# A change to a kernel

A Trainium2 kernel in raw Bass. Each change is traced through the code before it is run; then its result is given, and at the end why.

## The inputs

The reference program's inputs, by name, type and shape:

~~~text
L0_attn_hidden_states: float32 [2, 2048, 256]
L0_attn_wq: float32 [256, 1024]
L0_attn_wk: float32 [256, 1024]
L0_attn_wv: float32 [256, 1024]
L0_attn_wo: float32 [1024, 256]
L0_attn_rel_bias: float32 [32, 16]
L0_ffn_gate_w: float32 [8, 256]
L0_ffn_gate_b: float32 [8]
L0_ffn_expert_w: float32 [8, 256, 256]
L0_ffn_expert_b: float32 [8, 256]
~~~

## The kernel

This version passes the check below. Parts that the changes do not touch are left out, as marked.

~~~python
import numpy as np
import concourse.bass as bass
from concourse import mybir
from contextlib import ExitStack
B, S, D = 2, 2048, 256
H, DK = 16, 64
PAIRS = H // 2
BUCKETS = 32
E = 8
KT = D // 128
TT = S // 128
QC = 512
CHUNKS = S // QC
QT = QC // 128
BAND = 3 * 128
EPS = 1e-5
M_UNIT = 256.0
STEPS = B * CHUNKS * TT
BUCKET_FROM = [0, 1, 2, 3, 4, 5, 6, 7, 8, 12, 16, 23, 32, 46, 64, 91]
MAX_ROW = 96
W_UNIT = 64.0
def key_tiles(c):
    near = [j for j in range(QT * c - 1, QT * c + QT + 1) if 0 <= j < TT]
    return [j for j in range(TT) if j not in near] + near
def band_span(c, j):
    lo, hi = max(128 * (j - 1), QC * c), min(128 * (j + 2), QC * (c + 1))
    return (lo - QC * c, hi - QC * c, lo - 128 * (j - 1)) if lo < hi else None
def pre_span(i, kc):
    lo, hi = max(128 * (i - 1), 512 * kc), min(128 * (i + 2), 512 * (kc + 1))
    return (lo - 512 * kc, hi - 512 * kc, lo - 128 * (i - 1)) if lo < hi else None
PIECES = QT * 2 * 4
PER_STEP = 3
LAST_PRE = (PIECES - 1) // PER_STEP
POOL_SUMS = LAST_PRE + 1
PSUM_P = POOL_SUMS - 1
PSUM_V = TT - POOL_SUMS - 1
RING = 4
SLOTS = B * CHUNKS
FILLS = 3 * 4
G_ALL = SLOTS * PAIRS
FF = E * KT
LN_STEPS = 2 * TT + 7
JOBS = {1: ("proj", 0), 3: ("den", 0), 5: ("proj", 1), 7: ("proj", 2), 10: ("y", 0), 11: ("y", 1), 12: ("max", 0), 14: ("proj", 3)}
DIVIDE_AT = 5
def jobs_of(g):
    out = []
    for s, (kind, n) in sorted(JOBS.items()):
        if kind == "proj":
            if g % CHUNKS == CHUNKS - 1:
                continue
            n += 4 * (g % CHUNKS)
        out.append((s, kind, n))
    return out
def pieces_of(s):
    return range(PER_STEP * s, min(PER_STEP * (s + 1), PIECES)) if s <= LAST_PRE else range(0)
# ... lines 56 to 69 left out
def layer(nc, x, w_pairs, wo, rel_bias, gate_wT, gate_b, expert_wT, expert_bT, onehot, rows, eye, out, w_scratch, t_scratch):
    f32, f16 = mybir.dt.float32, mybir.dt.float16
    ACT, ALU, AX = mybir.ActivationFunctionType, mybir.AluOpType, mybir.AxisListType
    ctx = ExitStack()
    with ctx:
        def sb(name, shape, dt):
            return ctx.enter_context(nc.sbuf_tensor(name, shape, dt))
        def pb(name, shape, dt):
            return ctx.enter_context(nc.psum_tensor(name, shape, dt))
        def sem(name):
            return ctx.enter_context(nc.semaphore(name))
# ... lines 81 to 85 left out
        prob = sb("prob", [128, RING, 2, QC], f32)
        accv = sb("accv", [128, 2, QC], f32)
        accp = sb("accp", [128, 2, QC], f32)
        o_raw = sb("o_raw", [128, QC], f32)
        rden = sb("rden", [128, QC], f32)
        o_n = sb("o_n", [128, QC], f32)
        t1 = sb("t1", [128, 2, BAND], f32)
        t2f = sb("t2f", [128, 2, BAND], f32)
        t2 = sb("t2", [128, 2, BAND], f16)
        w3 = sb("w3", [128, 3, KT, 128], f32)
        wh = sb("wh", [128, 3, KT, 128], f16)
        wl = sb("wl", [128, 3, KT, 128], f16)
        wo_s = sb("wo_s", [128, PAIRS + 1, D], f32)
        ident = sb("ident", [128, 128], f32)
        ident16 = sb("ident16", [128, 128], f16)
        ones = sb("ones", [128, 128], f32)
        mpart = sb("mpart", [128, 2, QT, 4], f32)
        mcol = sb("mcol", [128, 2 * QT], f32)
        mrow = sb("mrow", [2 * QT, 128], f16)
        rowc = sb("rowc", [96, 3, TT], f32)
# ... lines 106 to 121 left out
        def area(n, lo=0, hi=128):
            return qk[lo:hi, 2 * S * n:2 * S * (n + 1)]
        def by_query(n):
            return [area(n + b).rearrange("p (c h q) -> p c h q", c=CHUNKS, h=2) for b in range(B)]
        def by_key(n):
            return [area(n + b).rearrange("p (h s) -> p h s", h=2) for b in range(B)]
# ... lines 128 to 142 left out
        pre = pb("pre", [128, 2, 512], f32)
        po = pb("po", [128, 512], f32)
        pm = pb("pm", [128, 512], f32)
        consts_in = sem("consts_in")
        rel_in = sem("rel_in")
        set_pool = sem("set_pool")
# ... lines 149 to 163 left out
        t2_cast = sem("t2_cast")
        fill = sem("fill")
        hi_a = sem("hi_a")
        lo_v = sem("lo_v")
        v_a = sem("v_a")
        far_set = sem("far_set")
        q_dup = sem("q_dup")
        k_dup = sem("k_dup")
        pre_ready = sem("pre_ready")
        pre_used = sem("pre_used")
        m_col = sem("m_col")
# ... lines 175 to 177 left out
        st_ready = sem("st_ready")
# ... lines 179 to 181 left out
        o_out = sem("o_out")
        sum_v = sem("sum_v")
        sum_p = sem("sum_p")
        joined = sem("joined")
        den_ready = sem("den_ready")
        den_out = sem("den_out")
        divided = sem("divided")
        y_ready = sem("y_ready")
        y_add = sem("y_add")
        y_zero = sem("y_zero")
# ... lines 192 to 211 left out
        NBAND = sum(band_span(c, j) is not None for c in range(CHUNKS) for j in range(TT)) * B
        GROUPS = TT // 4
        def step_of(n):
            g, s = divmod(n % STEPS, TT)
            return g, s, key_tiles(g % CHUNKS)[s]
        def band_of(n):
            g, s, j = step_of(n)
            return band_span(g % CHUNKS, j)
        def sums_before(i, n, pool):
            g, s = divmod(n, TT)
            if pool:
                return (i * SLOTS + g + 1) * PSUM_P + max(s, 1)
            return (i * SLOTS + g + 1) * PSUM_V + max(s - POOL_SUMS, 1)
        @block.sync
        def _(sp):
# ... lines 227 to 233 left out
            sp.dma_start(far[64:96, 0, :], rel_bias[31:32, :].broadcast_to((32, H))).then_inc(rel_in, 16)
            sp.dma_start(far[64:96, 1, :], rel_bias[15:16, :].broadcast_to((32, H))).then_inc(rel_in, 16)
            sp.dma_start(w3[:, :, :, :].rearrange("p n k c -> p (n k c)"), w_pairs[0, :, :]).then_inc(w_in, 16)
            sp.dma_start(wo_s[:, 1:PAIRS + 1, :], wo.rearrange("(a p) n -> p a n", p=128)).then_inc(consts_in, 16)
            sp.dma_start(gwT[:, :, :], gate_wT.rearrange("(k p) e -> p k e", p=128)).then_inc(consts_in, 16)
            sp.dma_start(eb[:, :], expert_bT).then_inc(consts_in, 16)
            sp.dma_start(g1[0:1, 0, :], gate_b).then_inc(consts_in, 16)
            sp.wait_ge(dist_out, 2)
            sp.dma_start(w_scratch, by_dist).then_inc(scratch_out, 16)
# ... lines 243 to 250 left out
            def duplicates(count, b):
                sp.wait_ge(hi_a, count * 16 + 8)
                sp.dma_start(q2[b][0:64, :, :, :], q1[b][0:64, :, :, :]).then_inc(q_dup, 16)
                sp.wait_ge(hi_a, count * 16 + 16)
                sp.dma_start(k2[b][64:128, :, :], k1[b][0:64, :, :]).then_inc(k_dup, 16)
            def max_in(G, g):
                sp.wait_ge(m_row, G + 1)
                sp.dma_start(q1[g // CHUNKS][MAX_ROW:MAX_ROW + 1, g % CHUNKS, :, :].rearrange("p h (t q) -> p (h t) q", q=128),
                             mrow[:, :]).then_inc(m_in, 16)
            duplicates(0, 0)
            max_in(0, 0)
            with sp.Fori(0, PAIRS) as i:
# ... lines 263 to 266 left out
                sp.dma_start(w3[:, :, :, :].rearrange("p n k c -> p (n k c)"),
                             w_pairs[bass.ds(i + 1, 1), :, :].rearrange("a p n -> p (a n)")).then_inc(w_in, 16)
                sp.wait_ge(t2_cast, i + 1)
                sp.dma_start(t2f[:, :, :], t_scratch[1, bass.ds(2 * i + 2, 2), :, :].rearrange("h p u -> p h u")).then_inc(t2_in, 16)
                for g in range(SLOTS):
                    if g % CHUNKS == 2:
                        duplicates(i * B + g // CHUNKS + 1, 1 - g // CHUNKS)
                    max_in(i * SLOTS + g + 1, (g + 1) % SLOTS)
            sp.wait_ge(y_ready, 2 * (G_ALL + 1))
            sp.wait_ge(exp_done, STEPS * PAIRS + 3)
            sp.wait_ge(pv_done, STEPS * PAIRS + RING)
            sp.wait_ge(sum_v, (G_ALL + 1) * PSUM_V)
            sp.wait_ge(sum_p, (G_ALL + 1) * PSUM_P)
            sp.wait_ge(q_dup, 16 * (B * PAIRS + 1))
# ... lines 281 to 289 left out
        @block.gpsimd
        def _(pool):
            nc.gpsimd.memset(ones[:, :], 1.0).then_inc(set_pool, 1)
            nc.gpsimd.memset(wo_s[:, 0, :], 0.0).then_inc(set_pool, 1)
            nc.gpsimd.memset(accp[:, :, :], 1.0).then_inc(sum_p, PSUM_P)
            pool.nop().then_inc(divided, 1)
            def divide(G):
                pool.wait_ge(den_out, G + 1)
                pool.wait_ge(o_out, G + 1)
                pool.wait_ge(y_ready, 2 * G + 2)
                nc.gpsimd.tensor_tensor(o_n[:, :], o_raw[:, :], rden[:, :], ALU.mult).then_inc(divided, 1)
            with pool.Fori(0, PAIRS) as i:
                for n in range(STEPS):
                    g, s, _ = step_of(n)
                    G = i * SLOTS + g
                    if 1 <= s < POOL_SUMS:
                        pool.wait_ge(exp_done, i * STEPS + n + 3)
                        if s == 1:
                            pool.wait_ge(joined, G + 1)
                            a, d = prob[:, 0, :, :], prob[:, 1, :, :]
                        else:
                            pool.wait_ge(sum_p, (G + 1) * PSUM_P + s - 1)
                            a, d = accp[:, :, :], prob[:, s % RING, :, :]
                        nc.gpsimd.tensor_tensor(accp[:, :, :], a, d, ALU.add).then_inc(sum_p, 1)
                    if s == DIVIDE_AT:
                        divide(G)
            divide(G_ALL)
        @block.tensor
        def _(pe):
            def transposes(k):
                for g in range(GROUPS):
                    n = k * GROUPS + g
                    pe.wait_ge(xn_ready, n + 1)
                    if n >= 2:
                        pe.wait_ge(xh_a, KT * (n - 1))
                        pe.wait_ge(xl_v, KT * (n - 1))
                    for a in range(KT):
                        for t in range(4):
                            last = nc.tensor.transpose(st[:, 2 * (g % 2) + a, 128 * t:128 * t + 128],
                                                       xn[:, g % 2, D * t + 128 * a:D * t + 128 * a + 128], ident[:, :])
                    last.then_inc(tr_ready, 1)
            def project(b, f, bank):
# ... lines 332 to 336 left out
                else:
                    for t in range(4):
                        at = S * b + 128 * (4 * (f - 8) + t)
                        terms = [(t_[:, k, at:at + 128], w[:, 2, k, :]) for k in range(KT) for w, t_ in ((wh, xh), (wl, xh), (wh, xl))]
                        for n, (t_, w) in enumerate(terms):
                            last = nc.tensor.matmul(bank[:, 128 * t:128 * t + 128], t_, w, start=(n == 0), stop=(n == len(terms) - 1))
                last.then_inc(fill, 1)
            def scores(i, n):
                g, s, j = step_of(n)
                b, c = divmod(g, CHUNKS)
                G = i * SLOTS + n // TT
                if s == 0:
                    pe.wait_ge(m_in, (G + 1) * 16)
                    if c == 0:
                        P = i * B + n // (CHUNKS * TT)
                        pe.wait_ge(q_dup, P * 16 + 16)
                        pe.wait_ge(k_dup, P * 16 + 16)
                        pe.wait_ge(lo_v, P * 16 + 16)
                pe.wait_ge(exp_done, i * STEPS + n + 1)
                for h in range(2):
                    o = st[:, 2 * (n % 2) + h, :]
                    nc.tensor.matmul(o, k1[b][0:MAX_ROW + 1, h, 128 * j:128 * j + 128], q1[b][0:MAX_ROW + 1, c, h, :],
                                     start=True, stop=False)
                    last = nc.tensor.matmul(o, k2[b][:, h, 128 * j:128 * j + 128], q2[b][:, c, h, :], start=False, stop=True)
                last.then_inc(st_ready, 1)
            def piece(G, g, u):
                b, c = divmod(g, CHUNKS)
                t, h, kc = u // 8, u // 4 % 2, u % 4
                pe.wait_ge(pre_used, G * PIECES + u + 1)
                o = pre[:, u % 2, :]
                span = pre_span(QT * c + t, kc)
                last = nc.tensor.matmul(o, q1[b][0:MAX_ROW, c, h, 128 * t:128 * t + 128],
                                        k1[b][0:MAX_ROW, h, 512 * kc:512 * kc + 512], start=True, stop=span is None)
                if span:
                    lo, hi, at = span
                    last = nc.tensor.matmul(o[:, lo:hi], ident16[:, :], t2[:, h, at:at + hi - lo], start=False, stop=True)
                last.then_inc(pre_ready, 1)
            def maxima(G):
                pe.wait_ge(m_col, G + 1)
                nc.tensor.transpose(pm[0:2 * QT, 0:128], mcol[:, :], ident[:, :]).then_inc(m_tr, 1)
            def values(i, n):
                g, s, j = step_of(n)
                pe.wait_ge(exp_done, i * STEPS + n + 3)
                if s == 0:
                    pe.wait_ge(o_out, i * SLOTS + g + 1)
                    if g % CHUNKS == 0:
                        pe.wait_ge(v_a, (i * B + g // CHUNKS) * 4 + 4)
                for h in range(2):
                    last = nc.tensor.matmul(po[64 * h:64 * h + 64, :], v[:, g // CHUNKS, j, 64 * h:64 * h + 64],
                                            prob[:, n % RING, h, :], start=(s == 0), stop=(s == TT - 1))
                last.then_inc(pv_done, 1)
            def denominators(G):
                pe.wait_ge(joined, G + 1)
                for h in range(2):
                    last = nc.tensor.matmul(pm[64 * h:64 * h + 64, :], ones[:, 0:64], accv[:, h, :], start=True, stop=True)
                last.then_inc(den_ready, 1)
            def output(G, n, hp1):
                pe.wait_ge(divided, G + 2)
                for t in range(2):
                    last = nc.tensor.matmul(pm[:, D * t:D * t + D], o_n[:, 128 * (2 * n + t):128 * (2 * n + t) + 128],
                                            wo_s[:, bass.ds(hp1, 1), :].rearrange("p a d -> p (a d)"), start=True, stop=True)
                last.then_inc(y_ready, 1)
            def bank_left(i, g, job):
                s, kind, n = job
                G = i * SLOTS + g
                if kind == "den":
                    pe.wait_ge(den_out, G + 1)
                elif kind == "y":
                    pe.wait_ge(y_add, 2 * G + n + 3)
                elif kind == "max":
                    pe.wait_ge(m_row, G + 2)
                elif n < 8:
                    pe.wait_ge(lo_v, (i * B + g // CHUNKS + 1) * 16 + 2 * n + 2)
                else:
                    pe.wait_ge(v_a, (i * B + g // CHUNKS + 1) * 4 + n - 7)
            pe.nop().then_inc(pv_done, RING)
            pe.nop().then_inc(y_ready, 2)
            pe.wait_ge(consts_in, 16 * 7)
            pe.wait_ge(set_v, 1)
            for n in range(2):
                nc.tensor.matmul(pre[0:H, n, :], rb[:, 2, :], hot[:, n, :], start=True, stop=True).then_inc(dist_ready, 1)
            for b in range(B):
                transposes(b)
# ... lines 420 to 432 left out
                piece(0, 0, u)
            maxima(0)
            pe.wait_ge(v_a, 4)
            scores(0, 0)
            pe.wait_ge(set_pool, 2)
            with pe.Fori(0, PAIRS) as i:
                before = (SLOTS - 1, jobs_of(SLOTS - 1)[-1])
                for n in range(STEPS):
                    g, s, _ = step_of(n)
                    G = i * SLOTS + g
                    scores(i, n + 1)
                    if s <= LAST_PRE:
                        if s == 0 and g % CHUNKS == CHUNKS - 1:
                            pe.wait_ge(far_set, (i * B + g // CHUNKS + 1) * 2 + 2)
                            pe.wait_ge(hi_a, (i * B + g // CHUNKS + 1) * 16 + 16)
                            if g == SLOTS - 1:
                                pe.wait_ge(t2_cast, i + 2)
                        for u in pieces_of(s):
                            piece(G + 1, (g + 1) % SLOTS, u)
                    values(i, n)
                    for at, kind, k in jobs_of(g):
                        if at != s:
                            continue
                        if before[0] > g:
# ... lines 457 to 465 left out
                        elif kind == "den":
                            denominators(G)
                        elif kind == "y":
                            output(G, k, i if g == 0 else i + 1)
                        else:
                            maxima(G + 1)
            pe.wait_ge(m_row, G_ALL + 1)
            denominators(G_ALL)
            pe.wait_ge(den_out, G_ALL + 1)
            for n in range(2):
                if n:
                    pe.wait_ge(y_add, 2 * G_ALL + 3)
                output(G_ALL, n, PAIRS)
            pe.wait_ge(y_add, 2 * G_ALL + 4)
            def back(b, t):
                n = b * CHUNKS + t
                pe.wait_ge(ff_acc, (n + 1) * FF)
                if n:
                    pe.wait_ge(ft_out, n)
                for a in range(4):
                    for k in range(KT):
                        last = nc.tensor.transpose(pre[:, a // 2, D * (a % 2) + 128 * k:D * (a % 2) + 128 * k + 128],
                                                   accf[t % 2][:, k, 128 * a:128 * a + 128], ident[:, :])
                last.then_inc(ft_ready, 1)
# ... lines 490 to 518 left out
        def _(act):
            def ln_sqrt(k):
                act.wait_ge(ln_add, k + 1)
                nc.scalar.activation(std[:, :], var[:, :], ACT.Sqrt).then_inc(ln_sq, 1)
            def high_tokens(k):
                for g in range(GROUPS):
                    act.wait_ge(tr_ready, k * GROUPS + g + 1)
                    for a in range(KT):
                        at = S * (k % B) + 512 * g
                        act.activation(xh[:, a, at:at + 512], st[:, 2 * (g % 2) + a, :], ACT.Copy,
                                       accum_out=psums[:, a, g:g + 1]).then_inc(xh_a, 1)
            def split_weights(k):
                act.wait_ge(w_in, 16 * (k + 1))
                nc.scalar.activation(wh[:, :, :, :], w3[:, :, :, :], ACT.Copy, scale=W_UNIT).then_inc(w_hi, 1)
            def high(b, f, bank, P):
                act.wait_ge(fill, P * FILLS + f + 1)
                if f < 8:
                    t = f % 4
                    for h in range(2):
                        dst = q1[b][0:64, t, h, :] if f < 4 else k1[b][0:64, h, QC * t:QC * t + QC]
                        nc.scalar.activation(dst, bank[64 * h:64 * h + 64, :], ACT.Copy, scale=1.0 / W_UNIT).then_inc(hi_a, 1)
                else:
                    nc.scalar.activation(v[:, b, 4 * (f - 8):4 * (f - 8) + 4, :].rearrange("p t d -> p (t d)"), bank,
                                         ACT.Copy, scale=1.0 / W_UNIT).then_inc(v_a, 1)
            def cast_table(k):
                act.wait_ge(t2_in, 16 * (k + 1))
                nc.scalar.activation(t2[:, :, :], t2f[:, :, :], ACT.Copy).then_inc(t2_cast, 1)
            def max_row(G):
                act.wait_ge(m_tr, G + 1)
                nc.scalar.activation(mrow[:, :], pm[0:2 * QT, 0:128], ACT.Copy, scale=-1.0 / M_UNIT).then_inc(m_row, 1)
            def probs(i, n, bands):
                g, s, _ = step_of(n)
                if band_of(n):
                    bands += 1
                    act.wait_ge(band_in, i * NBAND + bands + 1)
                else:
                    act.wait_ge(st_ready, i * STEPS + n + 1)
                act.wait_ge(pv_done, i * STEPS + n + 1)
                was = n - RING
                pool = was % TT < POOL_SUMS
                act.wait_ge(sum_p if pool else sum_v, sums_before(i, was, pool))
                nc.scalar.activation(prob[:, n % RING, :, :], st[:, 2 * (n % 2):2 * (n % 2) + 2, :], ACT.Exp).then_inc(exp_done, 1)
                return bands
            def out_of_psum(i, g):
                act.wait_ge(pv_done, i * STEPS + (g + 1) * TT + RING)
                act.wait_ge(divided, i * SLOTS + g + 2)
                nc.scalar.activation(o_raw[:, :], po[:, :], ACT.Copy).then_inc(o_out, 1)
            act.wait_ge(dist_ready, 2)
            for n in range(2):
                nc.scalar.activation(by_dist[:, n, :], pre[0:H, n, :], ACT.Copy).then_inc(dist_out, 1)
# ... lines 569 to 573 left out
                high(0, f, st[:, f % 4, :], 0)
                if f == 7:
                    cast_table(0)
            max_row(0)
            act.nop().then_inc(exp_done, 2)
            act.wait_ge(scratch_out, 16)
            probs(0, 0, 0)
            with act.Fori(0, PAIRS) as i:
                bands = 0
                for n in range(STEPS):
                    g, s, _ = step_of(n)
                    G = i * SLOTS + g
                    bands = probs(i, n + 1, bands)
                    if s == TT - 1:
                        out_of_psum(i, g)
                    if s == 0 and g == CHUNKS - 1:
                        split_weights(i + 1)
                    if s == 0 and g == SLOTS - 1:
                        cast_table(i + 1)
                    for at, kind, k in jobs_of(g):
                        if at == s:
# ... lines 595 to 617 left out
        def _(dve):
            def statistics(k, src, b):
                base = k * LN_STEPS
                for t in range(TT):
                    nc.vector.bn_stats(stats[:, t, :], src[:, TT * b + t, :]).then_inc(lnv, 1)
                dve.wait_ge(lnv, base + TT)
                for t in range(TT):
                    nc.vector.bn_aggr(mv[:, t, :], stats[:, t, :]).then_inc(lnv, 1)
                dve.wait_ge(lnv, base + 2 * TT)
                nc.vector.tensor_scalar(var[:, :], mv[:, :, 1], EPS, None, ALU.add).then_inc(ln_add, 1)
                dve.wait_ge(ln_sq, k + 1)
                nc.vector.reciprocal(rstd[:, :], std[:, :]).then_inc(lnv, 1)
                dve.wait_ge(lnv, base + 2 * TT + 1)
                nc.vector.tensor_tensor(newton[:, :], rstd[:, :], rstd[:, :], ALU.mult).then_inc(lnv, 1)
                dve.wait_ge(lnv, base + 2 * TT + 2)
                nc.vector.tensor_tensor(newton[:, :], newton[:, :], var[:, :], ALU.mult).then_inc(lnv, 1)
                dve.wait_ge(lnv, base + 2 * TT + 3)
                nc.vector.tensor_scalar(newton[:, :], newton[:, :], -0.5, 1.5, ALU.mult, ALU.add).then_inc(lnv, 1)
                dve.wait_ge(lnv, base + 2 * TT + 4)
                nc.vector.tensor_tensor(rstd[:, :], rstd[:, :], newton[:, :], ALU.mult).then_inc(lnv, 1)
                dve.wait_ge(lnv, base + 2 * TT + 5)
            def low_tokens(k, g):
                for a in range(KT):
                    n = (k * GROUPS + g) * KT + a
                    at = S * (k % B) + 512 * g
                    dve.wait_ge(xh_a, n + 1)
                    nc.vector.tensor_tensor(xl[:, a, at:at + 512], st[:, 2 * (g % 2) + a, :], xh[:, a, at:at + 512],
                                            ALU.subtract).then_inc(xl_v, 1)
# ... lines 646 to 661 left out
            def residual(ln, r, b):
                for t in range(TT):
                    a = TT * b + t
                    last = nc.vector.tensor_scalar(y[:, a, :], y[:, a, :], mv[:, t, 0:1], rstd[:, t:t + 1], ALU.subtract, ALU.mult)
                last.then_inc(lnv, 1)
                dve.wait_ge(lnv, ln * LN_STEPS + 2 * TT + 6)
                dve.wait_ge(xr_in[b], 16)
                for t in range(TT):
                    a = TT * b + t
                    nc.vector.tensor_tensor(xr[:, a, :], xr[:, a, :], y[:, a, :], ALU.add).then_inc(res, 1)
                dve.wait_ge(res, r * TT + TT)
                nc.vector.memset(g1[0:1, 6, 1:2], 0.0).then_inc(lnv, 1)
            def low_weights(k):
                dve.wait_ge(w_hi, k + 1)
                nc.vector.scalar_tensor_tensor(wl[:, :, :, :], w3[:, :, :, :], W_UNIT, wh[:, :, :, :],
                                               ALU.mult, ALU.subtract).then_inc(w_lo, 1)
            def far_rows(first, b):
                for h in range(2):
                    nc.vector.tensor_scalar(q1[b][64:96, :, h, :].rearrange("p c (t q) -> p c t q", q=128),
                                            rowc[64:96, 1, :].rearrange("p (c t) -> p c t", c=CHUNKS).unsqueeze(3).broadcast_to((32, CHUNKS, QT, 128)),
                                            farv[64:96, bass.ds(first + h, 1)], None, ALU.mult).then_inc(far_set, 1)
            def low(b, f, bank, P):
                t = f % 4
                for h in range(2):
                    dve.wait_ge(hi_a, P * 16 + 2 * f + h + 1)
                    hi = q1[b][0:64, t, h, :] if f < 4 else k1[b][0:64, h, QC * t:QC * t + QC]
                    lo = q2[b][64:128, t, h, :] if f < 4 else k2[b][0:64, h, QC * t:QC * t + QC]
                    nc.vector.scalar_tensor_tensor(lo, bank[64 * h:64 * h + 64, :], 1.0 / W_UNIT, hi,
                                                   ALU.mult, ALU.subtract).then_inc(lo_v, 1)
            def piece_max(G, u):
                t, h, kc = u // 8, u // 4 % 2, u % 4
                dve.wait_ge(pre_ready, G * PIECES + u + 1)
                nc.vector.reduce_max(mpart[:, h, t, kc:kc + 1], pre[:, u % 2, :], AX.X).then_inc(pre_used, 1)
                if u == PIECES - 1:
                    dve.wait_ge(pre_used, G * PIECES + PIECES + 2)
                    nc.vector.reduce_max(mcol[:, :], mpart[:, :, :, :].rearrange("p h t k -> p (h t) k"), AX.X).then_inc(m_col, 1)
            def band(i, n, bands):
                span = band_of(n)
                if not span:
                    return bands
                lo, hi, at = span
                dve.wait_ge(st_ready, i * STEPS + n + 1)
                if bands == 0:
                    dve.wait_ge(t1_in, 16 * (i + 1))
                o = st[:, 2 * (n % 2):2 * (n % 2) + 2, lo:hi]
                nc.vector.tensor_tensor(o, o, t1[:, :, at:at + hi - lo], ALU.add).then_inc(band_in, 1)
                return bands + 1
            def add_probs(i, n):
                g, s, _ = step_of(n)
                k = s - POOL_SUMS
                G = i * SLOTS + g
                if k < 1:
                    return
                dve.wait_ge(exp_done, i * STEPS + n + 3)
                if k == 1:
                    dve.wait_ge(den_ready, G + 1)
                    a = prob[:, (n - 1) % RING, :, :]
                else:
                    dve.wait_ge(sum_v, (G + 1) * PSUM_V + k - 1)
                    a = accv[:, :, :]
                nc.vector.tensor_tensor(accv[:, :, :], a, prob[:, n % RING, :, :], ALU.add).then_inc(sum_v, 1)
            def join(G):
                dve.wait_ge(sum_v, (G + 1) * PSUM_V)
                dve.wait_ge(sum_p, (G + 1) * PSUM_P)
                nc.vector.tensor_tensor(accv[:, :, :], accv[:, :, :], accp[:, :, :], ALU.add).then_inc(joined, 1)
            def invert(G):
                dve.wait_ge(den_ready, G + 1)
                dve.wait_ge(divided, G + 1)
                nc.vector.reciprocal(rden[:, :], pm[:, :]).then_inc(den_out, 1)
            def add_output(G, g, n):
                dve.wait_ge(y_ready, 2 * G + n + 3)
                at = ((g - 1) % SLOTS) * QT + 2 * n
                o = y[:, at:at + 2, :].rearrange("p t d -> p (t d)")
                nc.vector.tensor_tensor(o, o, pm[:, :], ALU.add).then_inc(y_add, 1)
            dve.wait_ge(rel_in, 64)
            dve.wait_ge(consts_in, 16 * 7)
            nc.vector.tensor_tensor(rb[:, 2, :], rb[:, 0, :], rb[:, 1, :], ALU.subtract).then_inc(set_v, 1)
            nc.vector.tensor_tensor(far[64:96, 2, :], far[64:96, 0, :], far[64:96, 1, :], ALU.subtract).then_inc(set_v, 1)
            dve.wait_ge(set_v, 2)
# ... lines 741 to 767 left out
            nc.vector.memset(y[:, :, :], 0.0).then_inc(y_zero, 1)
            dve.wait_ge(y_zero, 1)
            nc.vector.memset(accv[:, :, :], 1.0).then_inc(sum_v, PSUM_V)
            nc.vector.memset(o_raw[:, :], 0.0).then_inc(o_out, 1)
            dve.nop().then_inc(y_add, 2)
            dve.nop().then_inc(pre_used, 2)
            dve.nop().then_inc(band_in, 1)
            for u in range(PIECES):
                piece_max(0, u)
            with dve.Fori(0, PAIRS) as i:
                bands = 0
                for n in range(STEPS):
                    g, s, _ = step_of(n)
                    G = i * SLOTS + g
                    bands = band(i, n + 1, bands)
                    for u in pieces_of(s):
                        piece_max(G + 1, u)
                    if s:
                        add_probs(i, n - 1)
                    elif g:
                        add_probs(i, n - 1)
# ... lines 789 to 805 left out
                                add_output(G, g, k)
            join(G_ALL)
            invert(G_ALL)
            for n in range(2):
                add_output(G_ALL, 0, n)
            dve.wait_ge(ew_hi, 1)
            nc.vector.scalar_tensor_tensor(ewl, ewf, W_UNIT, ewh, ALU.mult, ALU.subtract).then_inc(ew_lo, 1)
            dve.wait_ge(y_add, 2 * (G_ALL + 2))
            for b in range(B):
                statistics(B + 3 * b, y, b)
                residual(B + 3 * b, 2 * b, b)
# ... lines 817 to 841 left out
                def ft_copy(t):
                    dve.wait_ge(ft_ready, b * CHUNKS + t + 1)
                    nc.vector.tensor_copy(y[:, TT * b + 4 * t:TT * b + 4 * t + 4, :].rearrange("p a d -> p (a d)"),
                                          pre[:, :, :].rearrange("p a n -> p (a n)")).then_inc(ft_out, 1)
# ... lines 846 to 863 left out
def kernel(L0_attn_hidden_states, L0_attn_wq, L0_attn_wk, L0_attn_wv, L0_attn_wo, L0_attn_rel_bias,
# ... lines 865 to 880 left out
    aps = [nc.dram_tensor(n, a.shape, mybir.dt.from_np(a.dtype), kind="ExternalInput").ap() for n, a in arrays.items()]
    out = nc.dram_tensor("out", (B, S, D), mybir.dt.float32, kind="ExternalOutput").ap()
    tables = nc.dram_tensor("t_scratch", (2, H + 2, 128, BAND), mybir.dt.float32, kind="Internal").ap()
    scratch = nc.dram_tensor("w_scratch", (H, 2, 512), mybir.dt.float32, kind="Internal").ap()
# ... lines 885 to 888 left out
~~~

## The check

Each version is built for the chip and then run in the instruction-level simulator with its race detector on. The run must end, and the outputs must be finite and agree with the reference within bounds. A version can fail by a data race, a semaphore race, a deadlock, NaN or inf, wrong values, a read of memory that it has not written, or a refusal by the build. The simulator fills memory that was never written with NaN and refuses most reads of bytes that still belong to an earlier tile.

## Change 1, to the kernel above

~~~diff
--- before.py
+++ after.py
@@ -40,8 +40,12 @@
 G_ALL = SLOTS * PAIRS
 FF = E * KT
 LN_STEPS = 2 * TT + 7
-JOBS = {1: ("proj", 0), 3: ("den", 0), 5: ("proj", 1), 7: ("proj", 2), 10: ("y", 0), 11: ("y", 1), 12: ("max", 0), 14: ("proj", 3)}
-DIVIDE_AT = 5
+JOBS = {0: ("proj", 0), 2: ("den", 0), 4: ("y", 0), 5: ("y", 1), 6: ("y", 2), 7: ("y", 3), 9: ("proj", 1), 11: ("proj", 2),
+        12: ("max", 0), 14: ("proj", 3)}
+TREE = 5
+TREE_AT = [PIECES // 2 - 1, PIECES - 1]
+def piece_of(u):
+    return u // 8, u // 2 % 4, u % 2
 def jobs_of(g):
     out = []
     for s, (kind, n) in sorted(JOBS.items()):
@@ -87,19 +91,20 @@
         accv = sb("accv", [128, 2, QC], f32)
         accp = sb("accp", [128, 2, QC], f32)
         o_raw = sb("o_raw", [128, QC], f32)
-        rden = sb("rden", [128, QC], f32)
-        o_n = sb("o_n", [128, QC], f32)
+        rden = sb("rden", [128, 2, QT], f32)
+        s16 = sb("s16", [128, 2, S], f16)
+        mhead = sb("mhead", [128, 2], f32)
         t1 = sb("t1", [128, 2, BAND], f32)
         t2f = sb("t2f", [128, 2, BAND], f32)
         t2 = sb("t2", [128, 2, BAND], f16)
         w3 = sb("w3", [128, 3, KT, 128], f32)
         wh = sb("wh", [128, 3, KT, 128], f16)
         wl = sb("wl", [128, 3, KT, 128], f16)
-        wo_s = sb("wo_s", [128, PAIRS + 1, D], f32)
+        wo_p = [sb(f"wo_p{n}", [128, D], f32) for n in range(2)]
         ident = sb("ident", [128, 128], f32)
         ident16 = sb("ident16", [128, 128], f16)
         ones = sb("ones", [128, 128], f32)
-        mpart = sb("mpart", [128, 2, QT, 4], f32)
+        mpart = sb("mpart", [128, QT, 4], f32)
         mcol = sb("mcol", [128, 2 * QT], f32)
         mrow = sb("mrow", [2 * QT, 128], f16)
         rowc = sb("rowc", [96, 3, TT], f32)
@@ -185,7 +190,9 @@
         joined = sem("joined")
         den_ready = sem("den_ready")
         den_out = sem("den_out")
-        divided = sem("divided")
+        wo_in = [sem("wo_in0"), sem("wo_in1")]
+        copied = sem("copied")
+        tree = sem("tree")
         y_ready = sem("y_ready")
         y_add = sem("y_add")
         y_zero = sem("y_zero")
@@ -234,7 +241,6 @@
             sp.dma_start(far[64:96, 0, :], rel_bias[31:32, :].broadcast_to((32, H))).then_inc(rel_in, 16)
             sp.dma_start(far[64:96, 1, :], rel_bias[15:16, :].broadcast_to((32, H))).then_inc(rel_in, 16)
             sp.dma_start(w3[:, :, :, :].rearrange("p n k c -> p (n k c)"), w_pairs[0, :, :]).then_inc(w_in, 16)
-            sp.dma_start(wo_s[:, 1:PAIRS + 1, :], wo.rearrange("(a p) n -> p a n", p=128)).then_inc(consts_in, 16)
             sp.dma_start(gwT[:, :, :], gate_wT.rearrange("(k p) e -> p k e", p=128)).then_inc(consts_in, 16)
             sp.dma_start(eb[:, :], expert_bT).then_inc(consts_in, 16)
             sp.dma_start(g1[0:1, 0, :], gate_b).then_inc(consts_in, 16)
@@ -269,10 +275,13 @@
                 sp.wait_ge(t2_cast, i + 1)
                 sp.dma_start(t2f[:, :, :], t_scratch[1, bass.ds(2 * i + 2, 2), :, :].rearrange("h p u -> p h u")).then_inc(t2_in, 16)
                 for g in range(SLOTS):
+                    if g < 2:
+                        sp.wait_ge(y_ready, (i * SLOTS + g) * QT + 1)
+                        sp.dma_start(wo_p[g][:, :], wo[bass.ds(i * 128, 128), :]).then_inc(wo_in[g], 16)
                     if g % CHUNKS == 2:
                         duplicates(i * B + g // CHUNKS + 1, 1 - g // CHUNKS)
                     max_in(i * SLOTS + g + 1, (g + 1) % SLOTS)
-            sp.wait_ge(y_ready, 2 * (G_ALL + 1))
+            sp.wait_ge(y_ready, QT * G_ALL + 1)
             sp.wait_ge(exp_done, STEPS * PAIRS + 3)
             sp.wait_ge(pv_done, STEPS * PAIRS + RING)
             sp.wait_ge(sum_v, (G_ALL + 1) * PSUM_V)
@@ -290,14 +299,8 @@
         @block.gpsimd
         def _(pool):
             nc.gpsimd.memset(ones[:, :], 1.0).then_inc(set_pool, 1)
-            nc.gpsimd.memset(wo_s[:, 0, :], 0.0).then_inc(set_pool, 1)
+            nc.gpsimd.memset(wo_p[1][:, :], 0.0).then_inc(set_pool, 1)
             nc.gpsimd.memset(accp[:, :, :], 1.0).then_inc(sum_p, PSUM_P)
-            pool.nop().then_inc(divided, 1)
-            def divide(G):
-                pool.wait_ge(den_out, G + 1)
-                pool.wait_ge(o_out, G + 1)
-                pool.wait_ge(y_ready, 2 * G + 2)
-                nc.gpsimd.tensor_tensor(o_n[:, :], o_raw[:, :], rden[:, :], ALU.mult).then_inc(divided, 1)
             with pool.Fori(0, PAIRS) as i:
                 for n in range(STEPS):
                     g, s, _ = step_of(n)
@@ -311,9 +314,6 @@
                             pool.wait_ge(sum_p, (G + 1) * PSUM_P + s - 1)
                             a, d = accp[:, :, :], prob[:, s % RING, :, :]
                         nc.gpsimd.tensor_tensor(accp[:, :, :], a, d, ALU.add).then_inc(sum_p, 1)
-                    if s == DIVIDE_AT:
-                        divide(G)
-            divide(G_ALL)
         @block.tensor
         def _(pe):
             def transposes(k):
@@ -341,7 +341,7 @@
                         for n, (t_, w) in enumerate(terms):
                             last = nc.tensor.matmul(bank[:, 128 * t:128 * t + 128], t_, w, start=(n == 0), stop=(n == len(terms) - 1))
                 last.then_inc(fill, 1)
-            def scores(i, n):
+            def scores_wait(i, n):
                 g, s, j = step_of(n)
                 b, c = divmod(g, CHUNKS)
                 G = i * SLOTS + n // TT
@@ -353,16 +353,20 @@
                         pe.wait_ge(k_dup, P * 16 + 16)
                         pe.wait_ge(lo_v, P * 16 + 16)
                 pe.wait_ge(exp_done, i * STEPS + n + 1)
-                for h in range(2):
+            def scores_head(n, h):
+                g, s, j = step_of(n)
+                b, c = divmod(g, CHUNKS)
+                if True:
                     o = st[:, 2 * (n % 2) + h, :]
                     nc.tensor.matmul(o, k1[b][0:MAX_ROW + 1, h, 128 * j:128 * j + 128], q1[b][0:MAX_ROW + 1, c, h, :],
                                      start=True, stop=False)
                     last = nc.tensor.matmul(o, k2[b][:, h, 128 * j:128 * j + 128], q2[b][:, c, h, :], start=False, stop=True)
-                last.then_inc(st_ready, 1)
+                if h == 1:
+                    last.then_inc(st_ready, 1)
             def piece(G, g, u):
                 b, c = divmod(g, CHUNKS)
-                t, h, kc = u // 8, u // 4 % 2, u % 4
-                pe.wait_ge(pre_used, G * PIECES + u + 1)
+                t, kc, h = piece_of(u)
+                pe.wait_ge(copied if h else pre_used, G * PIECES // 2 + u // 2 + 1)
                 o = pre[:, u % 2, :]
                 span = pre_span(QT * c + t, kc)
                 last = nc.tensor.matmul(o, q1[b][0:MAX_ROW, c, h, 128 * t:128 * t + 128],
@@ -372,7 +376,7 @@
                     last = nc.tensor.matmul(o[:, lo:hi], ident16[:, :], t2[:, h, at:at + hi - lo], start=False, stop=True)
                 last.then_inc(pre_ready, 1)
             def maxima(G):
-                pe.wait_ge(m_col, G + 1)
+                pe.wait_ge(m_col, 3 * G + 3)
                 nc.tensor.transpose(pm[0:2 * QT, 0:128], mcol[:, :], ident[:, :]).then_inc(m_tr, 1)
             def values(i, n):
                 g, s, j = step_of(n)
@@ -388,13 +392,20 @@
             def denominators(G):
                 pe.wait_ge(joined, G + 1)
                 for h in range(2):
-                    last = nc.tensor.matmul(pm[64 * h:64 * h + 64, :], ones[:, 0:64], accv[:, h, :], start=True, stop=True)
+                    for t in range(QT):
+                        last = nc.tensor.matmul(pm[:, QT * h + t:QT * h + t + 1], accv[:, h, 128 * t:128 * t + 128], ones[:, 0:1],
+                                                start=True, stop=True)
                 last.then_inc(den_ready, 1)
-            def output(G, n, hp1):
-                pe.wait_ge(divided, G + 2)
-                for t in range(2):
-                    last = nc.tensor.matmul(pm[:, D * t:D * t + D], o_n[:, 128 * (2 * n + t):128 * (2 * n + t) + 128],
-                                            wo_s[:, bass.ds(hp1, 1), :].rearrange("p a d -> p (a d)"), start=True, stop=True)
+            def output(G, t, w, loads):
+                if t == 0:
+                    pe.wait_ge(o_out, G + 1)
+                    if w == 1:
+                        pe.wait_ge(set_pool, 2)
+                    if loads is not None:
+                        pe.wait_ge(wo_in[w], 16 * loads)
+                for h in range(2):
+                    last = nc.tensor.matmul(pm[:, D * h:D * h + D], o_raw[64 * h:64 * h + 64, 128 * t:128 * t + 128],
+                                            wo_p[w][64 * h:64 * h + 64, :], start=True, stop=True)
                 last.then_inc(y_ready, 1)
             def bank_left(i, g, job):
                 s, kind, n = job
@@ -402,7 +413,7 @@
                 if kind == "den":
                     pe.wait_ge(den_out, G + 1)
                 elif kind == "y":
-                    pe.wait_ge(y_add, 2 * G + n + 3)
+                    pe.wait_ge(y_add, (G * QT + n + 1) * 2 + 2)
                 elif kind == "max":
                     pe.wait_ge(m_row, G + 2)
                 elif n < 8:
@@ -410,8 +421,8 @@
                 else:
                     pe.wait_ge(v_a, (i * B + g // CHUNKS + 1) * 4 + n - 7)
             pe.nop().then_inc(pv_done, RING)
-            pe.nop().then_inc(y_ready, 2)
-            pe.wait_ge(consts_in, 16 * 7)
+            pe.nop().then_inc(y_ready, 1)
+            pe.wait_ge(consts_in, 16 * 6)
             pe.wait_ge(set_v, 1)
             for n in range(2):
                 nc.tensor.matmul(pre[0:H, n, :], rb[:, 2, :], hot[:, n, :], start=True, stop=True).then_inc(dist_ready, 1)
@@ -433,23 +444,29 @@
                 piece(0, 0, u)
             maxima(0)
             pe.wait_ge(v_a, 4)
-            scores(0, 0)
+            scores_wait(0, 0)
+            for h in range(2):
+                scores_head(0, h)
             pe.wait_ge(set_pool, 2)
             with pe.Fori(0, PAIRS) as i:
                 before = (SLOTS - 1, jobs_of(SLOTS - 1)[-1])
                 for n in range(STEPS):
                     g, s, _ = step_of(n)
                     G = i * SLOTS + g
-                    scores(i, n + 1)
-                    if s <= LAST_PRE:
-                        if s == 0 and g % CHUNKS == CHUNKS - 1:
-                            pe.wait_ge(far_set, (i * B + g // CHUNKS + 1) * 2 + 2)
-                            pe.wait_ge(hi_a, (i * B + g // CHUNKS + 1) * 16 + 16)
-                            if g == SLOTS - 1:
-                                pe.wait_ge(t2_cast, i + 2)
-                        for u in pieces_of(s):
-                            piece(G + 1, (g + 1) % SLOTS, u)
+                    scores_wait(i, n + 1)
+                    us = list(pieces_of(s))
+                    if s == 0 and g % CHUNKS == CHUNKS - 1:
+                        pe.wait_ge(far_set, (i * B + g // CHUNKS + 1) * 2 + 2)
+                        pe.wait_ge(hi_a, (i * B + g // CHUNKS + 1) * 16 + 16)
+                        if g == SLOTS - 1:
+                            pe.wait_ge(t2_cast, i + 2)
+                    for h in range(2):
+                        scores_head(n + 1, h)
+                        if us:
+                            piece(G + 1, (g + 1) % SLOTS, us.pop(0))
                     values(i, n)
+                    for u in us:
+                        piece(G + 1, (g + 1) % SLOTS, u)
                     for at, kind, k in jobs_of(g):
                         if at != s:
                             continue
@@ -466,17 +483,18 @@
                         elif kind == "den":
                             denominators(G)
                         elif kind == "y":
-                            output(G, k, i if g == 0 else i + 1)
+                            output(G, k, 0 if g else 1, (i + 1) if g else None)
                         else:
                             maxima(G + 1)
             pe.wait_ge(m_row, G_ALL + 1)
             denominators(G_ALL)
             pe.wait_ge(den_out, G_ALL + 1)
-            for n in range(2):
-                if n:
-                    pe.wait_ge(y_add, 2 * G_ALL + 3)
-                output(G_ALL, n, PAIRS)
-            pe.wait_ge(y_add, 2 * G_ALL + 4)
+            pe.wait_ge(wo_in[1], 16 * PAIRS)
+            for t in range(QT):
+                if t:
+                    pe.wait_ge(y_add, (G_ALL * QT + t) * 2 + 2)
+                output(G_ALL, t, 1, None)
+            pe.wait_ge(y_add, (G_ALL + 1) * QT * 2 + 2)
             def back(b, t):
                 n = b * CHUNKS + t
                 pe.wait_ge(ff_acc, (n + 1) * FF)
@@ -543,6 +561,13 @@
             def cast_table(k):
                 act.wait_ge(t2_in, 16 * (k + 1))
                 nc.scalar.activation(t2[:, :, :], t2f[:, :, :], ACT.Copy).then_inc(t2_cast, 1)
+            def copy_piece(G, u):
+                t, kc, _ = piece_of(u)
+                act.wait_ge(pre_ready, G * PIECES + u + 1)
+                if t % 2 == 0 and kc == 0:
+                    act.wait_ge(tree, (2 * G + t // 2 + 1) * TREE)
+                nc.scalar.activation(s16[:, t % 2, 512 * kc:512 * kc + 512], pre[:, 1, :], ACT.Copy,
+                                     scale=1.0 / M_UNIT).then_inc(copied, 1)
             def max_row(G):
                 act.wait_ge(m_tr, G + 1)
                 nc.scalar.activation(mrow[:, :], pm[0:2 * QT, 0:128], ACT.Copy, scale=-1.0 / M_UNIT).then_inc(m_row, 1)
@@ -561,7 +586,7 @@
                 return bands
             def out_of_psum(i, g):
                 act.wait_ge(pv_done, i * STEPS + (g + 1) * TT + RING)
-                act.wait_ge(divided, i * SLOTS + g + 2)
+                act.wait_ge(y_ready, (i * SLOTS + g + 1) * QT + 1)
                 nc.scalar.activation(o_raw[:, :], po[:, :], ACT.Copy).then_inc(o_out, 1)
             act.wait_ge(dist_ready, 2)
             for n in range(2):
@@ -574,6 +599,9 @@
                 high(0, f, st[:, f % 4, :], 0)
                 if f == 7:
                     cast_table(0)
+            act.nop().then_inc(copied, 1)
+            for u in range(1, PIECES, 2):
+                copy_piece(0, u)
             max_row(0)
             act.nop().then_inc(exp_done, 2)
             act.wait_ge(scratch_out, 16)
@@ -584,6 +612,9 @@
                     g, s, _ = step_of(n)
                     G = i * SLOTS + g
                     bands = probs(i, n + 1, bands)
+                    for u in pieces_of(s):
+                        if u % 2:
+                            copy_piece(G + 1, u)
                     if s == TT - 1:
                         out_of_psum(i, g)
                     if s == 0 and g == CHUNKS - 1:
@@ -689,12 +720,25 @@
                     nc.vector.scalar_tensor_tensor(lo, bank[64 * h:64 * h + 64, :], 1.0 / W_UNIT, hi,
                                                    ALU.mult, ALU.subtract).then_inc(lo_v, 1)
             def piece_max(G, u):
-                t, h, kc = u // 8, u // 4 % 2, u % 4
-                dve.wait_ge(pre_ready, G * PIECES + u + 1)
-                nc.vector.reduce_max(mpart[:, h, t, kc:kc + 1], pre[:, u % 2, :], AX.X).then_inc(pre_used, 1)
+                t, kc, h = piece_of(u)
+                if h == 0:
+                    dve.wait_ge(pre_ready, G * PIECES + u + 1)
+                    nc.vector.reduce_max(mpart[:, t, kc:kc + 1], pre[:, 0, :], AX.X).then_inc(pre_used, 1)
                 if u == PIECES - 1:
-                    dve.wait_ge(pre_used, G * PIECES + PIECES + 2)
-                    nc.vector.reduce_max(mcol[:, :], mpart[:, :, :, :].rearrange("p h t k -> p (h t) k"), AX.X).then_inc(m_col, 1)
+                    dve.wait_ge(pre_used, (G + 1) * (PIECES // 2) + 1)
+                    nc.vector.reduce_max(mcol[:, 0:QT], mpart[:, :, :], AX.X).then_inc(m_col, 1)
+            def tree_max(G, k):
+                base = (2 * G + k + 1) * TREE
+                dve.wait_ge(copied, G * PIECES // 2 + 8 * (k + 1) + 1)
+                width, n = S // 2, 0
+                while width >= 128:
+                    nc.vector.tensor_tensor(s16[:, :, 0:width], s16[:, :, 0:width], s16[:, :, width:2 * width], ALU.max).then_inc(tree, 1)
+                    n += 1
+                    dve.wait_ge(tree, base + n)
+                    width //= 2
+                nc.vector.reduce_max(mhead[:, :], s16[:, :, 0:2 * width], AX.X).then_inc(tree, 1)
+                dve.wait_ge(tree, base + n + 1)
+                nc.vector.tensor_scalar(mcol[:, QT + 2 * k:QT + 2 * k + 2], mhead[:, :], M_UNIT, None, ALU.mult).then_inc(m_col, 1)
             def band(i, n, bands):
                 span = band_of(n)
                 if not span:
@@ -726,15 +770,17 @@
                 nc.vector.tensor_tensor(accv[:, :, :], accv[:, :, :], accp[:, :, :], ALU.add).then_inc(joined, 1)
             def invert(G):
                 dve.wait_ge(den_ready, G + 1)
-                dve.wait_ge(divided, G + 1)
-                nc.vector.reciprocal(rden[:, :], pm[:, :]).then_inc(den_out, 1)
-            def add_output(G, g, n):
-                dve.wait_ge(y_ready, 2 * G + n + 3)
-                at = ((g - 1) % SLOTS) * QT + 2 * n
-                o = y[:, at:at + 2, :].rearrange("p t d -> p (t d)")
-                nc.vector.tensor_tensor(o, o, pm[:, :], ALU.add).then_inc(y_add, 1)
+                nc.vector.reciprocal(rden[:, :, :].rearrange("p h t -> p (h t)"), pm[:, 0:2 * QT]).then_inc(den_out, 1)
+                dve.wait_ge(den_out, G + 1)
+            def add_output(G, g, t):
+                at = ((g - 1) % SLOTS) * QT + t
+                dve.wait_ge(y_ready, G * QT + t + 2)
+                for h in range(2):
+                    nc.vector.scalar_tensor_tensor(y[:, at, :], pm[:, D * h:D * h + D], rden[:, h, t:t + 1], y[:, at, :],
+                                                   ALU.mult, ALU.add).then_inc(y_add, 1)
+                    dve.wait_ge(y_add, (G * QT + t) * 2 + h + 3)
             dve.wait_ge(rel_in, 64)
-            dve.wait_ge(consts_in, 16 * 7)
+            dve.wait_ge(consts_in, 16 * 6)
             nc.vector.tensor_tensor(rb[:, 2, :], rb[:, 0, :], rb[:, 1, :], ALU.subtract).then_inc(set_v, 1)
             nc.vector.tensor_tensor(far[64:96, 2, :], far[64:96, 0, :], far[64:96, 1, :], ALU.subtract).then_inc(set_v, 1)
             dve.wait_ge(set_v, 2)
@@ -770,10 +816,13 @@
             nc.vector.memset(accv[:, :, :], 1.0).then_inc(sum_v, PSUM_V)
             nc.vector.memset(o_raw[:, :], 0.0).then_inc(o_out, 1)
             dve.nop().then_inc(y_add, 2)
-            dve.nop().then_inc(pre_used, 2)
+            dve.nop().then_inc(pre_used, 1)
+            dve.nop().then_inc(tree, TREE)
             dve.nop().then_inc(band_in, 1)
             for u in range(PIECES):
                 piece_max(0, u)
+                if u in TREE_AT:
+                    tree_max(0, TREE_AT.index(u))
             with dve.Fori(0, PAIRS) as i:
                 bands = 0
                 for n in range(STEPS):
@@ -782,6 +831,8 @@
                     bands = band(i, n + 1, bands)
                     for u in pieces_of(s):
                         piece_max(G + 1, u)
+                        if u in TREE_AT:
+                            tree_max(G + 1, TREE_AT.index(u))
                     if s:
                         add_probs(i, n - 1)
                     elif g:
@@ -806,11 +857,11 @@
                                 add_output(G, g, k)
             join(G_ALL)
             invert(G_ALL)
-            for n in range(2):
-                add_output(G_ALL, 0, n)
+            for t in range(QT):
+                add_output(G_ALL, 0, t)
             dve.wait_ge(ew_hi, 1)
             nc.vector.scalar_tensor_tensor(ewl, ewf, W_UNIT, ewh, ALU.mult, ALU.subtract).then_inc(ew_lo, 1)
-            dve.wait_ge(y_add, 2 * (G_ALL + 2))
+            dve.wait_ge(y_add, (G_ALL + 1) * QT * 2 + 2)
             for b in range(B):
                 statistics(B + 3 * b, y, b)
                 residual(B + 3 * b, 2 * b, b)
~~~

### Trace

1. Hunks in diff order.
 - Constants: `JOBS` gets four "y" jobs at s=4..7, "den" at 2 and "proj" at 0, 9, 11, 14. `TREE`, `TREE_AT` and `piece_of` are new.
 - Buffers: `rden` shrinks, `s16` and `mhead` are new, `wo_s` becomes `wo_p[0..1]`, and `mpart` loses h.
 - Semaphores: `wo_in`, `copied` and `tree` replace `divided`.
 - Sync: loads `wo_p[g]` at g<2; one consts load is removed.
 - Pool: division removed; `wo_p[1]` zeroed.
 - PE: scores split into `scores_wait` and `scores_head`; pieces interleaved; far_set/hi_a/t2_cast waits moved; denominators as columns; outputs per t and h.
 - ACT: `copy_piece`; `out_of_psum` waits on `y_ready`.
 - DVE: `piece_max` for h=0 only, `tree_max`, and a scaled `add_output`.

2. Piece ring: do the counts line up? PIECES=32. Even u uses bank 0 and `pre_used`; odd u uses bank 1 and `copied`, each starting at 1. Piece u of group G waits for 16G+u//2+1, which is 1 plus all earlier uses of that bank. For u=0 this is 16G+1, for u=31 it is 16G+16. `mcol[:, 0:QT]` waits for 16(G+1)+1, which is all 16 reductions. These agree.

3. Tree: widths 1024, 512, 256, 128 give four `tensor_tensor`, then one `reduce_max` over 0:128, five in all, equal to `TREE`. `tree` starts at 5; base for G=0,k=0 is 5, and the waits run 6..10. `copy_piece` at t=2,kc=0 (u=17) waits for (0+1+1)*5=10, so s16 is not overwritten under the tree. The tree at u=15 waits for copied 8+1=9, supplied by u=1..15. `m_col` rises 3 per group and `maxima` waits 3G+3. Columns 0..3 are head 0 and 4..7 are head 1, as `(h t)` needs. Every s16 byte is copied before it is read.

4. y counts: `y_ready` starts at 1, and output(G,t) brings it to 4G+t+2, the value in `add_output`. `y_add` starts at 2 and ends each t at 2+2(4G+t+1), which is what `bank_left` waits for. `out_of_psum` waits for 4(G+1)+1, so o_raw is no longer being read. The denominators give 8 columns of `pm`, each [128,1], and `invert` reads `pm[:, 0:8]`. These agree.

5. wo loads: `wo_p[0]` reloads after y_ready 32i+1, when the prior pair's outputs that read `wo_p[0]` are finished, and PE waits for `wo_in[0]` at 16(i+1). For g=0 the call is `output(G, k, 0 if g else 1, (i + 1) if g else None)`. With loads None, no `wo_in[1]` wait is made. At i=1, g=0 PE reads `wo_p[1]`, written by the DMA issued at i=0, g=1. Is another edge present? The first PE wait on `wo_in[1]` is after the loop. Inside the loop no wait on `wo_in[1]` itself orders this read from the second pair on.

6. Output row tiles: h=0 contracts partitions 0..63 and h=1 contracts 64..127, back to back, both into `pm` on all 128 output partitions. The Trainium skill's PSUM page says that different row tiles may not access one bank at the same time, and nothing separates the two matmuls. That is a hardware hazard; whether the simulator models it is not visible here.

7. Moved waits. Before, PE ran `scores(i, n + 1)` first and then the three waits. Now the order is `scores_wait(i, n + 1)`, then
 `if g == SLOTS - 1: pe.wait_ge(t2_cast, i + 2)`
 and only then `scores_head(n + 1, h)`. Who raises `t2_cast`, and what stands in front of it?
 - `cast_table(0)` gives 1 in the prologue.
 - ACT's printed loop calls `cast_table(i + 1)` under `if s == 0 and g == SLOTS - 1`, after `bands = probs(i, n + 1, bands)` in the same trip.

8. Numbers for i=0, n=112 (g=7, s=0). PE needs t2_cast ≥ 2. ACT first runs probs(0, 113). Step 113 is g=7, s=1; key_tiles(3) puts 11..15 last, so j=1. band_span(3,1): lo=max(0,1536)=1536, hi=min(384,2048)=384, hence None. ACT therefore takes `act.wait_ge(st_ready, i * STEPS + n + 1)` = 114. `st_ready` reaches 114 only by `last.then_inc(st_ready, 1)` in scores_head(113, 1), since scores 0..112 give 113.

9. The cycle: PE waits for t2_cast 2 before scores 113; ACT waits for scores 113 before the cast that makes t2_cast 2. Could another path raise `t2_cast`? Sync only waits on it. The unseen ACT job lines come after the printed probs call in that trip, and the printed `cast_table(i + 1)` for i=0 is the one that belongs to this value. In the old order scores 113 was issued first, so ACT passed probs and reached the cast. The moved wait closes a loop that no timing opens.

10. The same move at g=3: far_set and hi_a precede scores_head(49). The hi_a values for f<8 come from groups 0 and 1, so that wait is met earlier. The `far_rows` call site is left out and is not judged. Where `join` sits against "den" at s=2 is also in left-out lines.

11. Other placements: for s≥1 the first two pieces need only uses from the preceding trip, and the third follows `scores_head(n + 1, 1)` and values, so ACT and DVE can free its bank. No second cycle appears there.

12. Weighing. The cycle of steps 7 to 9 is met in the first pair, at group 7, on every schedule. The missing `wo_in[1]` wait could matter only from the second pair on, which is never reached. The row-tile overlap of step 6 comes earlier in time, at s=4 of group 0, but counts only if the simulator tracks it. The forecast is a hang, with a race report as the lesser possibility.

Verdict before the run: it deadlocks (chance of passing: 3 in 100).

### Result

The version failed with a data race.

~~~text
PsumBankConflict: PSUM bank conflict (core 0): PE WRITE(pm) and the earlier PE WRITE(pm) both use PSUM bank 7, partitions 0-31, and nothing orders them: the earlier instruction is PE instruction #323 and engine PE is only synchronized with PE instructions through #316. PSUM collision: two Tensor Engine matmuls from different row tiles (stationary operands at SBUF partitions 0 and 64, tiling mode 64x128) write the same PSUM bank quadrant (partitions 0-127 and 0-127) without ordering. The PE array runs different row tiles of one tiling mode concurrently; on trn2 this is NRT error 1004 (PSUM_COLLISION) at 4 or more fp32 columns per matmul and silently wrong sums at 1-2 columns.
Prior Instruction I-1292 :  PE Matmult wait:S[set_pool]>=2 out=[dt.float32@pm_set:[[512, 128], [1, 256]]] in=[dt.float32@wo_p1_set:[[256, 64], [1, 256]], dt.float32@o_raw_set:[[512, 64], [1, 128]]] start_tensor_calc=True stop_tensor_calc=True tile_size=(64, 128) tile_position=(0, 0) 
Current Instruction I-1293 :  PE Matmult out=[dt.float32@pm_set+256:[[512, 128], [1, 256]]] in=[dt.float32@wo_p1_set+16384:[[256, 64], [1, 256]], dt.float32@o_raw_set+32768:[[512, 64], [1, 128]]] start_tensor_calc=True stop_tensor_calc=True tile_size=(64, 128) tile_position=(64, 0)  update:S[y_ready]++1
~~~

## Trying a fix

Step 6 holds: I-1292 at row 0 and I-1293 at row 64 write `pm` unordered. The repair can separate them with a completion wait; no PSUM bank is spare. Step 5 gets its wait, and steps 7 to 9 need repair too; `copy_piece` also stands before the cast.

~~~diff
--- before.py
+++ after.py
@@ -193,4 +193,5 @@
         wo_in = [sem("wo_in0"), sem("wo_in1")]
         copied = sem("copied")
+        y_half = sem("y_half")
         tree = sem("tree")
         y_ready = sem("y_ready")
@@ -407,4 +408,7 @@
                     last = nc.tensor.matmul(pm[:, D * h:D * h + D], o_raw[64 * h:64 * h + 64, 128 * t:128 * t + 128],
                                             wo_p[w][64 * h:64 * h + 64, :], start=True, stop=True)
+                    if h == 0:
+                        last.then_inc(y_half, 1)
+                        pe.wait_ge(y_half, G * QT + t + 1)
                 last.then_inc(y_ready, 1)
             def bank_left(i, g, job):
@@ -456,13 +460,14 @@
                     scores_wait(i, n + 1)
                     us = list(pieces_of(s))
-                    if s == 0 and g % CHUNKS == CHUNKS - 1:
+                    turn = s == 0 and g % CHUNKS == CHUNKS - 1
+                    for h in range(2):
+                        scores_head(n + 1, h)
+                        if us and not turn:
+                            piece(G + 1, (g + 1) % SLOTS, us.pop(0))
+                    if turn:
                         pe.wait_ge(far_set, (i * B + g // CHUNKS + 1) * 2 + 2)
                         pe.wait_ge(hi_a, (i * B + g // CHUNKS + 1) * 16 + 16)
                         if g == SLOTS - 1:
                             pe.wait_ge(t2_cast, i + 2)
-                    for h in range(2):
-                        scores_head(n + 1, h)
-                        if us:
-                            piece(G + 1, (g + 1) % SLOTS, us.pop(0))
                     values(i, n)
                     for u in us:
@@ -484,5 +489,5 @@
                             denominators(G)
                         elif kind == "y":
-                            output(G, k, 0 if g else 1, (i + 1) if g else None)
+                            output(G, k, 0 if g else 1, (i + 1) if g else i)
                         else:
                             maxima(G + 1)
@@ -613,4 +618,6 @@
                     G = i * SLOTS + g
                     bands = probs(i, n + 1, bands)
+                    if s == 0 and g == SLOTS - 1:
+                        cast_table(i + 1)
                     for u in pieces_of(s):
                         if u % 2:
@@ -620,6 +627,4 @@
                     if s == 0 and g == CHUNKS - 1:
                         split_weights(i + 1)
-                    if s == 0 and g == SLOTS - 1:
-                        cast_table(i + 1)
                     for at, kind, k in jobs_of(g):
                         if at == s:
~~~

`y_half` gains one per output and the wait asks for G*4+t+1, so row tile 64 starts after row tile 0; `y_add` orders the next pair. At groups 3 and 7 both score heads now precede the waits, and the cast precedes `copy_piece`, so ACT can raise `t2_cast`. `wo_in[1]` at 16*i covers the last load. The counts agree; the remaining risk is an order in left-out DVE or ACT lines that only later groups exercise. A pass is somewhat likelier than not. Chance of passing: 69 in 100.

The patched version passed the check.

The pass confirms that the version with all six hunks is clean in the simulator; it was not run on a chip. The `y_half` wait cures the reported fault. It gives up the overlap of the two row tiles, and the `turn` branch gives up the interleaved pieces at s=0 of groups 3 and 7. Neither the `wo_in[1]` wait nor the moved cast is proven necessary by a run.

## Why change 1 failed

The deciding rule stands in the message and in the Trainium skill's PSUM page: different row tiles may not write one bank at the same time. Disjoint columns and queue order do not help, because the array runs row tiles concurrently.

Before the change, `output` contracted all 128 rows of `o_n`, so both matmuls used the same full tile.

A chip would be harmed: at 256 columns both message and page give error 1004.

The trace in hindsight. Step 6 found the pair and the rule but left it open with "whether the simulator models it is not visible here". Step 12 then ranked it below the hang because it "counts only if the simulator tracks it". The result shows that the check tracks it and counts it as a data race. `JOBS` has `4: ("y", 0)`, so the pair is issued at group 0, s=4, against group 7 for the cycle.

The cycle of steps 7 to 9 recounts correctly, but no run shows it. The patched version lacks it: at s=0 of group 7 both score heads now come before PE's wait for `t2_cast`, and `cast_table` comes before `copy_piece`. The trace missed a second cycle in the same trip: `copy_piece(G + 1, u)` at u=1 stands before `cast_table(i + 1)` on ACT and waits for piece 1, which PE issues only after its wait for `t2_cast`. Step 11 looked only at s≥1, so its "No second cycle appears there" leaves this one out; putting the score heads before the waits would not have been enough.

Step 5's missing `wo_in[1]` wait is supplied in the patched version by `output(G, k, 0 if g else 1, (i + 1) if g else i)`.

To carry over. When a change splits a matmul's contraction into partition halves, check whether the halves become different row tiles writing one PSUM bank with no wait between them; disjoint columns and queue order do not make that safe. Rank such a pair by the step at which it is first issued.
